# Softmax-weighted 7x7 dynamic convolution followed by a batch-normalised bottleneck block

A Trainium2 kernel in raw Bass, and a series of changes to it. Each change is traced through the code, then its result is given.

The kernel splits each of four 64x64 images into four 32x32 parity grids and runs them as 16 pipelined steps, with `LAG` = 3 draining steps at the end. In one step the tensor engine convolves grid `s`, sums and transposes logits and transposes softmax weights for `p1`, and multiplies transposed pixels `xT` with banded weights `band` for `p2`, while `p3` is finished. Operands are split into high and low parts: the scalar engine writes the high part, the vector engine or Pool the low part, and in `mm3` three products rebuild the precision. Every queue runs its own program, and counting semaphores order them: `Step.count` gives the target for a per-step number of increments and `Step.dma` the same in units of 16. After the steps, stored `x1` and `y1` are loaded again for the normalised convolutions and the residual output.

## The inputs

The reference program's inputs, by name, type and shape:

~~~text
x: float32 [4, 256, 64, 64]
L0_conv_w1: float32 [128, 256, 7, 7]
L0_conv_b1: float32 [128]
L0_conv_w2: float32 [49, 128, 1, 1]
L0_conv_b2: float32 [49]
L1_conv_w1: float32 [64, 256, 1, 1]
L1_conv_g1: float32 [64]
L1_conv_b1: float32 [64]
L1_conv_w2: float32 [64, 64, 3, 3]
L1_conv_g2: float32 [64]
L1_conv_b2: float32 [64]
L1_conv_w3: float32 [256, 64, 1, 1]
L1_conv_g3: float32 [256]
L1_conv_b3: float32 [256]
~~~

## The kernel

This version passes the check below. Parts that the changes do not touch are left out, as marked.

~~~python
from contextlib import ExitStack
import numpy as np
import concourse.bass as bass
from concourse import mybir
F32 = mybir.dt.float32
F32R = mybir.dt.float32r
U32 = mybir.dt.uint32
ALU = mybir.AluOpType
ACT = mybir.ActivationFunctionType
AX_X = mybir.AxisListType.X
P = 128
B, C, H, W = 4, 256, 64, 64
CB = C // P
K = 7
KK = K * K
MID0 = 128
SH, SW = H // 2, W // 2
SPX = SH * SW
HALF = SPX // 2
HR = SH // 2
PAD = K // 2
PW = SW + 2 * PAD
PH = SH + 2 * PAD
PLANE = PH * PW
UPLANES = K * (PLANE - 1) + PW
PLANES = (2 * K - 1) * UPLANES
UK = K * KK
MB = 115
MS = [MB, MB, UK - 2 * MB]
NT = SH // 4
WIN = 4 + 2 * PAD
JV = WIN * K
MID1 = 64
STEPS = 4 * B
EPS = 1e-5
SELB = KK
SELW = SELB + MB + KK
LAG = 3
def window(h, t):
    return max(4 * t - PAD, HR * h), min(4 * t + 4 + PAD, HR * h + HR)
TILES = [[t for t in range(NT) if window(h, t)[0] < window(h, t)[1]] for h in range(2)]
UNITS = [(h, t) for h in range(2) for t in TILES[h]]
def build(nc, x, w1, b1, w2, b2, v1, g1, c1, v2, g2, c2, v3, g3, c3, out):
    attn_planes = nc.dram_tensor("attn_planes", (2, PLANES), F32, kind="Internal").ap()
    x1_dram = nc.dram_tensor("x1_dram", (STEPS, CB, P, SPX), F32, kind="Internal").ap()
    y1_dram = nc.dram_tensor("y1_dram", (STEPS, MID1, SPX), F32, kind="Internal").ap()
    top = ExitStack()
    with top:
        def sem(name):
            return top.enter_context(nc.semaphore(name))
        def sb(stack, name, shape, dt=F32):
            return stack.enter_context(nc.sbuf_tensor(name, shape, dt))
        ps = top.enter_context(nc.psum_tensor("ps", [P, 8, 512], F32))
# ... lines 54 to 95 left out
        band_lo = sb(l0b, "band_lo", [P, 4, WIN, SW], F32R)
        x1 = sb(l0b, "x1", [P, CB, 2, HALF])
        x1_hi = sb(l0b, "x1_hi", [P, CB, 2, HALF], F32R)
        x1_lo = sb(l0b, "x1_lo", [P, CB, 2, HALF], F32R)
# ... lines 100 to 116 left out
        l1a = ExitStack()
        h1_hi = sb(l1a, "h1_hi", [P, 2, 4, SH + 2, SW + 2], F32R)
        h1_lo = sb(l1a, "h1_lo", [P, 2, 4, SH + 2, SW + 2], F32R)
        l1a.close()
        l1b = ExitStack()
        x1in = sb(l1b, "x1in", [P, 2, 4, SPX])
        outs = sb(l1b, "outs", [P, 2, H, W])
        l1b.close()
        l1.close()
        zeroed, consts, masked, sel_ready = sem("zeroed"), sem("consts"), sem("masked"), sem("sel_ready")
        small_loaded, bn_loaded, w1_loaded = sem("small_loaded"), sem("bn_loaded"), [sem("w1_loaded0"), sem("w1_loaded1")]
        planes_zero = sem("planes_zero")
        prep_pe, prep_dve = sem("prep_pe"), sem("prep_dve")
        weff_done, whi_done, wlo_done = sem("weff_done"), sem("whi_done"), sem("wlo_done")
        x_loaded, xs_hi_done, xs_lo_done = sem("x_loaded"), sem("xs_hi_done"), sem("xs_lo_done")
        group_done, r_hi_done, r_lo_done = sem("group_done"), sem("r_hi_done"), sem("r_lo_done")
        usum_done, logits_done, lt_done = sem("usum_done"), sem("logits_done"), sem("lt_done")
        max_done, sub_done, exp_done = sem("max_done"), sem("sub_done"), sem("exp_done")
        norm_done, probs_done = sem("norm_done"), sem("probs_done")
        at_done, attn_done, attn_stored, attn_loaded = sem("at_done"), sem("attn_done"), sem("attn_stored"), sem("attn_loaded")
        bt_done, band_step, band_hi_done, band_lo_done = sem("bt_done"), sem("band_step"), sem("band_hi_done"), sem("band_lo_done")
        xq_loaded = [sem("xq_loaded0"), sem("xq_loaded1")]
        xt_done, xT_hi_done, xT_lo_done = sem("xt_done"), sem("xT_hi_done"), sem("xT_lo_done")
        unit_done, x1_hi_done, x1_done, x1_lo_done = sem("unit_done"), sem("x1_hi_done"), sem("x1_done"), sem("x1_lo_done")
        y_done, yhalf_done, y1_done = sem("y_done"), sem("yhalf_done"), sem("y1_done")
        x1_stored, y1_stored = [sem("x1_stored0"), sem("x1_stored1")], sem("y1_stored")
        y_loaded, borders, vt_done, v_hi_done, v_lo_done = sem("y_loaded"), sem("borders"), sem("vt_done"), sem("v_hi_done"), sem("v_lo_done")
        y_stat = sem("y_stat")
        dve_gate, pe_gate, sp_gate = sem("dve_gate"), sem("pe_gate"), sem("sp_gate")
        bn_dve, bn_pe, bn_act = sem("bn_dve"), sem("bn_pe"), sem("bn_act")
        relu1, h1_hi_done, h1_lo_done = sem("relu1"), sem("h1_hi_done"), sem("h1_lo_done")
        relu2, h2_hi_done, h2_lo_done = sem("relu2"), sem("h2_hi_done"), sem("h2_lo_done")
        c2_done, c2_copied, c2_stat = sem("c2_done"), sem("c2_copied"), sem("c2_stat")
        c3_done, c3_stat = sem("c3_done"), sem("c3_stat")
        f_done, f_added, f_out = sem("f_done"), sem("f_added"), sem("f_out")
        x1_back = [sem("x1_back0"), sem("x1_back1")]
        out_stored = [sem("out_stored0"), sem("out_stored1")]
        class Step:
            def __init__(self, n, q, back=0):
                self.n, self.q, self.back = n, q, back
                self.k = q - back
                self.b = self.k % 2
                self.a = (self.k // 2) % 2
            def live(self, ago=0):
                return not isinstance(self.n, int) or 0 <= 4 * self.n + self.k - ago < STEPS
            def count(self, per_step, i):
                return self.n * (4 * per_step) + (self.k * per_step + i + 1)
            def dma(self, per_step, i):
                return self.n * (64 * per_step) + 16 * (self.k * per_step + i + 1)
            def index(self):
                return self.n * 4 + self.k
            def image(self):
                return self.n + self.k // 4
            def ago(self, m):
                return Step(self.n, self.q, self.back + m)
        def each_step(eng, step):
            for q in range(4):
                step(0, q)
            with eng.Fori(1, B) as n:
                for q in range(4):
                    step(n, q)
            for q in range(LAG):
                step(B, q)
        def main_live(n):
            return not isinstance(n, int) or n < B
        block = top.enter_context(nc.Block())
        def store_out(sp, u):
            n2, g, cb = u // 4, (u // 2) % 2, u % 2
            for h in range(2):
                sp.wait_ge(f_out, 8 * u + 4 * h + 4)
                sp.dma_start(out[2 * g + n2, cb * P:(cb + 1) * P, 32 * h:32 * h + 32, :],
                             outs[:, u % 2, 32 * h:32 * h + 32, :]).then_inc(out_stored[u % 2], 16)
        def load_rows(sp, dst, n, a, done, r0=0, r1=SH):
            for cb in range(CB):
                src = x[n, cb * P:(cb + 1) * P].rearrange("p (r a) w -> p r a w", a=2)[:, r0:r1, a, :]
                sp.dma_start(dst[:, cb, r0:r1, :], src).then_inc(done, 16)
        def last_unit(t):
            return max(i for i, (h, tt) in enumerate(UNITS) if tt == t)
        def wait_slot(eng, p, t):
            if t >= 4:
                eng.wait_ge(unit_done, p.count(len(UNITS), last_unit(t - 4)))
            elif p.live(1):
                eng.wait_ge(unit_done, p.ago(1).count(len(UNITS), last_unit(t + 4)))
        @block.sync
        def _(sp):
# ... lines 202 to 236 left out
            def step(n, q):
                s, p1, p2, p3 = (Step(n, q, d) for d in range(4))
                at3, at2, following = p3.index(), p2.index(), (n + 1) % B
                if not isinstance(n, int):
                    at3, at2 = sp.snap(at3), sp.snap(at2)
                    following = sp.snap(following) if q == 2 else None
                if p3.live():
                    sp.wait_ge(x1_done, p3.count(4, 3))
                    store_x1(at3, 1)
                if q % 2 == 0 and main_live(n):
                    sp.wait_ge(xs_hi_done, s.count(2, 3))
                    sp.wait_ge(xs_lo_done, s.count(2, 3))
                    if q == 0:
                        load_rows(sp, xraw, n, 1, x_loaded)
                    else:
                        load_rows(sp, xraw, following, 0, x_loaded)
                if q % 2 == 1 and main_live(n):
                    load_xq(n, s, p2, 0)
                if p3.live():
                    sp.wait_ge(y1_done, p3.count(2, 1))
                    sp.dma_start(y1_dram[at3], y1[:, :, :].rearrange("m h e -> m (h e)")).then_inc(y1_stored, 16)
                if p1.live():
                    sp.wait_ge(attn_done, p1.count(2, 1))
                    sp.sem_inc(sp_gate, 1)
                    if p1.live(2):
                        sp.wait_ge(attn_loaded, p1.ago(2).dma(NT, NT - 1))
                    sp.dma_start(bass.AP(tensor=attn_planes.tensor, offset=p1.b * PLANES + PAD * UPLANES,
                                         ap=[[UPLANES, K], [PLANE, K], [1, PLANE]]),
                                 attn_pad[:, :, :].rearrange("k r c -> k (r c)")).then_inc(attn_stored, 16)
                if p2.live():
                    sp.wait_ge(x1_done, p2.count(4, 1))
                    store_x1(at2, 0)
                if p1.live():
                    sp.wait_ge(attn_stored, p1.dma(1, 0))
                    sp.sem_inc(sp_gate, 1)
                    if p1.live(1):
                        sp.wait_ge(bt_done, p2.count(2, 1))
                    for t in range(NT):
                        src = bass.AP(tensor=attn_planes.tensor,
                                      offset=p1.b * PLANES + (4 * t + WIN - 1) * PW + 2 * PAD,
                                      ap=[[PLANE - 1, JV], [UPLANES, 4], [1, SW]])
                        sp.dma_start(attn_jv[:, t, :], src).then_inc(attn_loaded, 16)
                if q % 2 == 1 and main_live(n):
                    load_xq(n, s, p2, 1)
            def store_x1(at, h):
                sp.dma_start(x1_dram[at][:, :, h * HALF:(h + 1) * HALF].rearrange("b p e -> p b e"),
                             x1[:, :, h, :]).then_inc(x1_stored[h], 16)
            def load_xq(n, s, p2, half):
                if p2.live():
                    sp.wait_ge(xt_done, p2.count(4, 1 if half == 0 else 3))
                    sp.sem_inc(sp_gate, 1)
                else:
                    sp.wait_ge(group_done, 1)
                load_rows(sp, xq, n, s.a, xq_loaded[half], half * HR, half * HR + HR)
            each_step(sp, step)
            sp.wait_ge(y1_stored, 16 * STEPS)
            for h in range(2):
                sp.wait_ge(x1_stored[h], 16 * STEPS)
            for i in range(8):
                for g in range(2):
                    sp.dma_start(y[64 * g:64 * g + 64, i, :], y1_dram[8 * g + i]).then_inc(y_loaded, 16)
            sp.wait_ge(c2_done, 16)
            for u in range(8):
                n2, g, cb = u // 4, (u // 2) % 2, u % 2
                if u >= 2:
                    sp.wait_ge(f_out, 8 * (u - 1))
                s0 = 8 * g + 4 * n2
                sp.dma_start(x1in[:, u % 2, :, :], x1_dram[s0:s0 + 4, cb].rearrange("s p e -> p s e")
                             ).then_inc(x1_back[u % 2], 16)
                if u >= 1:
                    store_out(sp, u - 1)
            store_out(sp, 7)
            for k in range(2):
                sp.wait_ge(out_stored[k], 16 * 8)
        @block.gpsimd
        def _(pool):
            pool.memset(zeros[:, :], 0.0).then_inc(zeroed, 1)
            for t in (ident[:, :], gavg[:, :], self32[:, :], mask[:, :, :]):
                pool.memset(t, 0.0).then_inc(consts, 1)
            for t in (xs_hi, xs_lo):
                for b in range(2):
                    for c0 in (0, PAD + SW):
                        pool.memset(t[:, b, :, :, c0:c0 + PAD].bitcast(F32), 0.0).then_inc(consts, 1)
            pool.memset(band[:, :, :, :], 0.0).then_inc(consts, 1)
            pool.memset(attn_pad[:, :, :], 0.0).then_inc(consts, 1)
            pool.wait_ge(consts, 14)
            puts = [(ident[:, :], 1.0, 0, [[-1, P]], 1), (gavg[:, :], 0.5, 0, [[-1, P]], 1),
                    (self32[:, :], 1.0, -SELB, [[1, SELW]], -1)]
            puts += [(mask[32 * g:32 * g + 32, :, :], 1.0, -PAD, [[1, K], [1, SW]], -1) for g in range(4)]
            puts += [(gavg[:, :], 0.5, d, [[-1, P]], 1) for d in (64, -64)]
            for i, (t, value, base, pattern, per_partition) in enumerate(puts):
                if i:
                    pool.wait_ge(masked, i)
                pool.affine_select(out=t, in_=t, compare_op=ALU.not_equal, fill=value, base=base, pattern=pattern,
                                   channel_multiplier=per_partition).then_inc(masked, 1)
            pool.wait_ge(masked, len(puts))
            def split_lo(s):
                for kb in range(CB):
                    pool.wait_ge(xs_hi_done, s.count(2, kb))
                    pool.tensor_tensor(xs_lo[:, s.b, kb, :, PAD:PAD + SW], xraw[:, kb, :, s.b::2],
                                       xs_hi[:, s.b, kb, :, PAD:PAD + SW].bitcast(F32), ALU.subtract
                                       ).then_inc(xs_lo_done, 1)
            split_lo(Step(0, 0))
            def step(n, q):
                s, p1, p2, p3 = (Step(n, q, d) for d in range(4))
                nxt = Step(n, q, -1)
                for t in range(NT):
                    if p2.live():
                        pool.wait_ge(band_hi_done, p2.count(NT, t))
                        wait_slot(pool, p2, t)
                        pool.tensor_tensor(band_lo[:, t % 4, :, :], band[:, t % 2, :, :],
                                           band_hi[:, t % 4, :, :].bitcast(F32), ALU.subtract
                                           ).then_inc(band_lo_done, 1)
                    if t == 1 and main_live(n):
                        if s.live(1):
                            pool.wait_ge(group_done, p1.count(6, 5))
                        split_lo(nxt)
            each_step(pool, step)
            pool.wait_ge(y1_done, 2 * STEPS)
            pool.wait_ge(unit_done, len(UNITS) * STEPS)
            for h in range(2):
                pool.wait_ge(x1_stored[h], 16 * STEPS)
            pool.wait_ge(y1_stored, 16 * STEPS)
            for t in (h1_hi, h1_lo):
                for e in (0, SH + 1):
                    pool.memset(t[:, :, :, e, :].bitcast(F32), 0.0).then_inc(borders, 1)
                    pool.memset(t[:, :, :, 1:SH + 1, e:e + 1].bitcast(F32), 0.0).then_inc(borders, 1)
            for t in (v2_hi, v2_lo, v3_hi, v3_lo):
                pool.memset(t[:, :, :].bitcast(F32), 0.0).then_inc(borders, 1)
        @block.scalar
        def _(act):
            def copy(dst, src):
                return act.activation(dst, src, ACT.Copy)
            act.wait_ge(prep_pe, 3)
            for kb in range(CB):
                copy(v1pack[:, kb, 0:MID1], psT[:, kb * MID1:(kb + 1) * MID1]).then_inc(whi_done, 1)
            act.wait_ge(masked, 7)
            copy(sel[:, :], self32[:, :]).then_inc(sel_ready, 1)
            act.wait_ge(consts, 14)
            def split_hi(s, which):
                for kb in which:
                    copy(xs_hi[:, s.b, kb, :, PAD:PAD + SW], xraw[:, kb, :, s.b::2]).then_inc(xs_hi_done, 1)
            act.wait_ge(x_loaded, 32)
            split_hi(Step(0, 0), range(CB))
            for i in range(CB * K):
                kb, v = i // K, i % K
                act.wait_ge(weff_done, i + 1)
                copy(w_hi[:, kb, v, :], psR[i % 2][:, 0:UK]).then_inc(whi_done, 1)
            def step(n, q):
                s, p1, p2, p3 = (Step(n, q, d) for d in range(4))
                nxt = Step(n, q, -1)
                def x_out(p, h):
                    for cb in range(CB):
                        if cb == 0:
                            act.wait_ge(unit_done, p.count(len(UNITS), 4 if h == 0 else 9))
                            if p.live(1):
                                act.wait_ge(y_done, p.ago(1).count(2, h))
                        copy(x1_hi[:, cb, h, :], psX[cb]).then_inc(x1_hi_done, 1)
                    if p.live(1):
                        act.wait_ge(x1_stored[h], p.ago(1).dma(1, 0))
                    for cb in range(CB):
                        copy(x1[:, cb, h, :], psX[cb]).then_inc(x1_done, 1)
                def logit(h):
                    act.wait_ge(usum_done, p1.count(2, h))
                    if p1.live(1) and h == 0:
                        act.wait_ge(lt_done, p2.count(1, 0))
                    act.activation(logits[:, h * HALF:(h + 1) * HALF], (psU if h == 0 else psT)[0:KK, :],
                                   ACT.Identity, bias=beff[:, 0:1]).then_inc(logits_done, 1)
                def xT(pair):
                    t = 2 * pair
                    act.wait_ge(xt_done, p2.count(4, pair))
                    wait_slot(act, p2, t + 1)
                    copy(xT_hi[:, t % 4:t % 4 + 2, :], psXT.rearrange("p (t c) -> p t c", c=C)).then_inc(xT_hi_done, 1)
                def bandhi(t):
                    act.wait_ge(band_step, p2.count(NT * K, t * K + K - 1))
                    wait_slot(act, p2, t)
                    copy(band_hi[:, t % 4, :, :], band[:, t % 2, :, :]).then_inc(band_hi_done, 1)
                def rhi(g):
                    h, m = g // 3, g % 3
                    act.wait_ge(group_done, s.count(6, g))
                    if p1.live():
                        act.wait_ge(usum_done, p1.count(2, 1))
                    copy(r_hi[0:MS[m], m, h * HALF:(h + 1) * HALF], psR[g % 2][0:MS[m], :]).then_inc(r_hi_done, 1)
                def attn(h):
                    act.wait_ge(at_done, p1.count(2, h))
                    if h == 0 and p1.live(1):
                        act.wait_ge(attn_stored, p2.dma(1, 0))
                    src = (psT if h == 0 else psU)[0:KK, :].rearrange("k (r c) -> k r c", c=SW)
                    copy(attn_pad[:, PAD + HR * h:PAD + HR * (h + 1), PAD:PAD + SW], src).then_inc(attn_done, 1)
                def yhalf(p, h):
                    act.wait_ge(y_done, p.count(2, h))
                    if h == 1 or p.live(1):
                        act.wait_ge(y1_done, p.count(2, h) - 1)
                    copy(y1half[:, :], psU[MID1:P, :]).then_inc(yhalf_done, 1)
                main, two, one, three = main_live(n), p2.live(), p1.live(), p3.live()
                if three:
                    x_out(p3, 1)
                if two:
                    xT(0)
                if one:
                    logit(0)
                if two:
                    bandhi(0)
                if one:
                    logit(1)
                if main:
                    rhi(0)
                if two:
                    bandhi(1), xT(1)
                if main:
                    if p1.live():
                        act.wait_ge(group_done, p1.count(6, 5))
                    if q % 2 == 1:
                        act.wait_ge(x_loaded, n * 64 + 32 * ((q + 1) // 2 + 1))
                    split_hi(nxt, [0])
                if two:
                    bandhi(2)
                if main:
                    rhi(1)
                    split_hi(nxt, [1])
                if one:
                    act.wait_ge(sub_done, p1.count(1, 0))
                    act.activation(expo[:, :, :], expo[:, :, :], ACT.Exp).then_inc(exp_done, 1)
                if three:
                    yhalf(p3, 1)
                if two:
                    bandhi(3), xT(2)
                if one:
                    attn(0)
                if two:
                    bandhi(4)
                if main:
                    rhi(2)
                if one:
                    attn(1)
                if two:
                    bandhi(5)
                    x_out(p2, 0)
                if main:
                    rhi(3)
                if two:
                    bandhi(6)
                    xT(3)
                    yhalf(p2, 0)
                if main:
                    rhi(4)
                if two:
                    bandhi(7)
                if main:
                    rhi(5)
            each_step(act, step)
            act.wait_ge(borders, 12)
# ... lines 489 to 498 left out
            def root(i, k):
                act.wait_ge(bn_dve, k)
                act.activation(mv[:, 8:10], mv[:, 6:8], ACT.Sqrt).then_inc(bn_act, 1)
# ... lines 502 to 522 left out
            for u in range(8):
                cb = u % 2
                for k in range(8):
                    h, a, b = k // 4, (k // 2) % 2, k % 2
                    act.wait_ge(f_added, 8 * u + k + 1)
                    if u >= 2 and k % 4 == 0:
                        act.wait_ge(out_stored[u % 2], 16 * (2 * (u // 2 - 1) + 2))
                    act.activation(outs[:, u % 2, 32 * h + a:32 * h + 32:2, b::2],
# ... lines 531 to 533 left out
        def _(pe):
            def mm3(dst, l_hi, l_lo, r_hi_, r_lo_, first, last, **kw):
                pe.matmul(dst, l_hi, r_hi_, start=first, stop=False, **kw)
                pe.matmul(dst, l_hi, r_lo_, start=False, stop=False, **kw)
                return pe.matmul(dst, l_lo, r_hi_, start=False, stop=last, **kw)
# ... lines 539 to 559 left out
            def step(n, q):
# ... lines 561 to 581 left out
                def usum(h):
                    if h == 0:
                        pe.wait_ge(r_hi_done, p1.count(6, 5))
                        pe.wait_ge(r_lo_done, p1.count(6, 5))
                        if p1.live(2):
                            pe.wait_ge(y1_done, p3.count(2, 0))
                    elif p1.live(1):
                        pe.wait_ge(attn_done, p2.count(2, 0))
                    bank = psU if h == 0 else psT
                    order = [PAD] + [u for u in range(K) if u != PAD]
                    parts = [(u, m) for u in order for m in range(3)
                             if KK * u < MB * m + MS[m] and KK * (u + 1) > MB * m]
                    for i, (u, m) in enumerate(parts):
                        lo, hi = max(HR * h, PAD - u), min(HR * h + HR, SH + PAD - u)
                        at = SELB - (MB * m - KK * u)
                        for j, r in enumerate((r_hi, r_lo)):
                            mm = pe.matmul(bank[0:KK, (lo - HR * h) * SW:(hi - HR * h) * SW], sel[0:MS[m], at:at + KK],
                                           r[0:MS[m], m, (lo + u - PAD) * SW:(hi + u - PAD) * SW],
                                           start=(i == 0 and j == 0), stop=(i == len(parts) - 1 and j == 1),
                                           skip_group_check=True)
                    mm.then_inc(usum_done, 1)
                def logits_T():
                    pe.wait_ge(logits_done, p1.count(2, 1))
                    pe.sem_inc(pe_gate, 1)
                    for t in range(NT):
                        mm = pe.transpose(psT[:, t * KK:(t + 1) * KK], logits[:, t * P:(t + 1) * P], ident[0:KK, 0:KK])
                    mm.then_inc(lt_done, 1)
                def attn_T(h):
                    bank = psT if h == 0 else psU
                    pe.wait_ge(probs_done, p1.count(1, 0))
                    if h == 1 and p3.live():
                        pe.wait_ge(y1_done, p3.count(2, 1))
                    pe.sem_inc(pe_gate, 1)
                    for t in range(4):
                        mm = pe.transpose(bank[0:KK, t * P:(t + 1) * P], probs[:, 4 * h + t, :], ident[:, :])
                    mm.then_inc(at_done, 1)
                def band_T(last):
                    if not last:
                        pe.wait_ge(attn_loaded, p2.dma(NT, NT - 1))
                        if p2.live(1):
                            pe.wait_ge(band_step, p3.count(NT * K, (NT - 1) * K - 1))
                        for t in range(NT - 1):
                            mm = pe.transpose(psB[:, t * JV:(t + 1) * JV], attn_jv[:, t, :], ident[0:JV, 0:JV])
                    else:
                        pe.wait_ge(xT_lo_done, p2.count(4, 2))
                        mm = pe.transpose(psXT[:, 0:JV], attn_jv[:, NT - 1, :], ident[0:JV, 0:JV])
                    mm.then_inc(bt_done, 1)
                def x_T(pair):
                    if pair % 2 == 0:
                        pe.wait_ge(xq_loaded[pair // 2], n * 64 + 32 * ((q - 2) // 2 + 1))
                    if pair == 3:
                        pe.wait_ge(band_step, p2.count(NT * K, NT * K - 1))
                    elif pair:
                        pe.wait_ge(xT_lo_done, p2.count(4, pair - 1))
                    elif p2.live(1):
                        pe.wait_ge(xT_lo_done, p3.count(4, 3))
                    for t in range(2):
                        r = 4 * (2 * pair + t)
                        for kb in range(CB):
                            mm = pe.transpose(psXT[:, t * C + kb * P:t * C + (kb + 1) * P],
                                              xq[:, kb, r:r + 4, p2.b::2], ident[:, :])
                    mm.then_inc(xt_done, 1)
                def unit(i):
                    h, t = UNITS[i]
                    first = t == TILES[h][0]
                    if first:
                        if h == 1:
                            pe.wait_ge(x1_lo_done, p2.count(4, 1))
                            pe.wait_ge(x1_done, p2.count(4, 1))
                        elif p2.live(1):
                            pe.wait_ge(x1_lo_done, p3.count(4, 3))
                            pe.wait_ge(x1_done, p3.count(4, 3))
                    pe.wait_ge(band_lo_done, p2.count(NT, t))
                    pe.wait_ge(xT_lo_done, p2.count(4, t // 2))
                    lo, hi = window(h, t)
                    win = slice(lo - (4 * t - PAD), hi - (4 * t - PAD))
                    for cb in range(CB):
                        cols = slice(cb * P, (cb + 1) * P)
                        mm = mm3(psX[cb][:, (lo - HR * h) * SW:(hi - HR * h) * SW],
                                 xT_hi[:, t % 4, cols], xT_lo[:, t % 4, cols],
                                 band_hi[:, t % 4, win, :], band_lo[:, t % 4, win, :],
                                 first, t == TILES[h][-1], skip_group_check=True)
                    mm.then_inc(unit_done, 1)
                def proj(p, h):
                    pe.wait_ge(x1_lo_done, p.count(4, 2 * h + 1))
                    if h == 1:
                        if Step(n, q, 1).live():
                            pe.wait_ge(logits_done, p1.count(2, 0))
                    elif p1.live():
                        pe.wait_ge(attn_done, p1.count(2, 1))
                    if h == 1 or p.live(1):
                        pe.wait_ge(y1_done, p.count(2, h) - 1)
                    for cb in range(CB):
                        for j, r in enumerate((x1_hi, x1_lo)):
                            mm = pe.matmul(psU, v1pack[:, cb, :], r[:, cb, h, :],
                                           start=(cb == 0 and j == 0), stop=(cb == CB - 1 and j == 1))
                    mm.then_inc(y_done, 1)
                main, two, one, three = main_live(n), p2.live(), p1.live(), p3.live()
                for slot in range(12):
                    if main:
                        conv(slot // 2, slot % 2)
                    if one and slot in (0, 1):
                        usum(slot)
                    if two and slot == 0:
                        band_T(False)
                    if two and slot in (0, 2, 4, 8):
                        x_T((0, 2, 4, 8).index(slot))
                    if one and slot == 2:
                        logits_T()
                    if three and slot == 3:
                        proj(p3, 1)
                    if one and slot in (4, 5):
                        attn_T(slot - 4)
                    if two and slot == 6:
                        band_T(True)
                    if two and 1 <= slot <= 5:
                        unit(slot - 1)
                    if two and 7 <= slot <= 11:
                        unit(slot - 2)
                    if two and slot == 8:
                        proj(p2, 0)
            each_step(pe, step)
            pe.wait_ge(bn_loaded, 16 * 16)
            pe.wait_ge(y1_done, 2 * STEPS)
            for t in range(9):
                if t == 8:
                    pe.wait_ge(v_lo_done, 2)
                pe.transpose(ps[:, t % 8, 0:MID1], v2raw[:, :, t::9], ident[0:MID1, 0:MID1]).then_inc(vt_done, 1)
            for cb in range(CB):
                pe.wait_ge(v_lo_done, 2 * (2 + cb))
                pe.transpose(ps[:, 1 + cb, 0:P], v3raw[:, cb, :, :], ident[:, :]).then_inc(vt_done, 1)
            def average(k, col):
                pe.wait_ge(bn_dve, k)
                pe.matmul(ps[:, 7, 0:1], gavg[:, :], mv[:, col:col + 1], start=True, stop=True).then_inc(bn_pe, 1)
            average(BN1_MEAN, 0)
            average(BN1_VAR, 4)
            pe.wait_ge(v_lo_done, 22)
            pe.wait_ge(v_hi_done, 22)
            pe.wait_ge(borders, 12)
            for k in range(16):
                sub, h = k // 2, k % 2
                n2, a, b = sub // 4, (sub // 2) % 2, sub % 2
# ... lines 724 to 737 left out
            def last(k, cb, g, sub, h):
                return mm3(ps[:, k % 8, :], v3_hi[:, g, cb * P:(cb + 1) * P], v3_lo[:, g, cb * P:(cb + 1) * P],
                           h2_hi[:, sub, h * HALF:(h + 1) * HALF], h2_lo[:, sub, h * HALF:(h + 1) * HALF], True, True)
# ... lines 741 to 756 left out
        def _(dve):
            def minus(dst, a, b):
                return dve.tensor_tensor(dst, a, b, ALU.subtract)
# ... lines 760 to 774 left out
            def step(n, q):
                s, p1, p2, p3 = (Step(n, q, d) for d in range(4))
                def x_out(p, h):
                    if p.live(1):
                        dve.wait_ge(y_done, p.ago(1).count(2, h))
                    for cb in range(CB):
                        dve.wait_ge(x1_done, p.count(4, 2 * h + cb))
                        minus(x1_lo[:, cb, h, :], psX[cb], x1_hi[:, cb, h, :].bitcast(F32)).then_inc(x1_lo_done, 1)
                def xT(pair):
                    slots = slice(2 * pair % 4, 2 * pair % 4 + 2)
                    dve.wait_ge(xT_hi_done, p2.count(4, pair))
                    wait_slot(dve, p2, 2 * pair + 1)
                    minus(xT_lo[:, slots, :], psXT.rearrange("p (t c) -> p t c", c=C), xT_hi[:, slots, :].bitcast(F32)
                          ).then_inc(xT_lo_done, 1)
                def build_band(t):
                    dve.wait_ge(bt_done, p2.count(2, t // (NT - 1)))
                    if t >= 2:
                        dve.wait_ge(band_lo_done, p2.count(NT, t - 2))
                    elif p2.live(1):
                        dve.wait_ge(band_lo_done, p3.count(NT, t + 6))
                    w = (psB[:, t * JV:(t + 1) * JV] if t < NT - 1 else psXT[:, 0:JV]).rearrange("p (j v) -> p j v", v=K)[:, ::-1, :]
                    for v in range(K):
                        if v or t or p2.live(1):
                            dve.wait_ge(band_step, p2.count(NT * K, t * K + v) - 1)
                        dve.sem_inc(dve_gate, 1)
                        dve.copy_predicated(band[:, t % 2, :, :],
                                            mask[:, v:v + 1, :].bitcast(U32).to_broadcast([P, WIN, SW]),
                                            w[:, :, v:v + 1].to_broadcast([P, WIN, SW])).then_inc(band_step, 1)
                def rlo(g):
                    h, m = g // 3, g % 3
                    part = slice(h * HALF, (h + 1) * HALF)
                    dve.wait_ge(r_hi_done, s.count(6, g))
                    minus(r_lo[0:MS[m], m, part], psR[g % 2][0:MS[m], :], r_hi[0:MS[m], m, part].bitcast(F32)
                          ).then_inc(r_lo_done, 1)
                def softmax_top():
                    dve.wait_ge(lt_done, p1.count(1, 0))
                    lt = psT[:, 0:NT * KK].rearrange("p (t k) -> p t k", k=KK)
                    dve.tensor_reduce(smx[:, 0, :], lt, AX_X, ALU.max).then_inc(max_done, 1)
                    dve.wait_ge(max_done, p1.count(1, 0))
                    if p1.live(1):
                        dve.wait_ge(probs_done, p2.count(1, 0))
                    minus(expo[:, :, :], lt, smx[:, 0, :].unsqueeze(2).to_broadcast([P, NT, KK])).then_inc(sub_done, 1)
                def softmax_end():
                    dve.wait_ge(exp_done, p1.count(1, 0))
                    dve.tensor_reduce(smx[:, 1, :], expo[:, :, :], AX_X, ALU.add).then_inc(norm_done, 1)
                    dve.wait_ge(norm_done, p1.count(2, 0))
                    dve.reciprocal(smx[:, 2, :], smx[:, 1, :]).then_inc(norm_done, 1)
                    dve.wait_ge(norm_done, p1.count(2, 1))
                    if p1.live(1):
                        dve.wait_ge(at_done, p2.count(2, 1))
                    dve.tensor_tensor(probs[:, :, :], expo[:, :, :],
                                      smx[:, 2, :].unsqueeze(2).to_broadcast([P, NT, KK]), ALU.mult
                                      ).then_inc(probs_done, 1)
                def y_out(p, h):
                    dve.wait_ge(yhalf_done, p.count(2, h))
                    if p.live(1):
                        dve.wait_ge(y1_stored, p.ago(1).dma(1, 0))
                    dve.tensor_tensor(y1[:, h, :], psU[0:MID1, :], y1half[:, :], ALU.add).then_inc(y1_done, 1)
                main, two, one, three = main_live(n), p2.live(), p1.live(), p3.live()
                if three:
                    x_out(p3, 1)
                if two:
                    xT(0), build_band(0), build_band(1)
                if main:
                    rlo(0)
                if two:
                    xT(1)
                if one:
                    softmax_top()
                if two:
                    build_band(2)
                if main:
                    rlo(1)
                if one:
                    softmax_end()
                if three:
                    y_out(p3, 1)
                if two:
                    build_band(3), xT(2), build_band(4)
                if main:
                    rlo(2)
                if two:
                    build_band(5)
                    x_out(p2, 0)
                    build_band(6)
                if main:
                    rlo(3)
                if two:
                    build_band(7), xT(3)
                    y_out(p2, 0)
                if main:
                    rlo(4)
                if main:
                    rlo(5)
            each_step(dve, step)
            dve.wait_ge(borders, 12)
            for t in range(9):
                for g in range(2):
                    rows = slice(64 * g, 64 * g + 64)
                    dve.wait_ge(v_hi_done, 2 * t + g + 1)
                    minus(v2_lo[rows, t, rows], ps[rows, t % 8, 0:MID1], v2_hi[rows, t, rows].bitcast(F32)
                          ).then_inc(v_lo_done, 1)
            for cb in range(CB):
                for g in range(2):
# ... lines 879 to 883 left out
            def link(op):
                done[0] += 1
                op.then_inc(bn_dve, 1)
                dve.wait_ge(bn_dve, done[0])
            def affine(i, width, var, mean, gamma, beta, roots):
                link(dve.tensor_scalar(mv[:, 6:8], var, EPS, None, ALU.add))
                dve.wait_ge(bn_act, roots)
                sc, sh = scale[:, i:i + width], shift[:, i:i + width]
                link(dve.reciprocal(mv[:, 10:12], mv[:, 8:10]))
                link(dve.tensor_tensor(sc, mv[:, 10:10 + width], gamma, ALU.mult))
                link(dve.tensor_tensor(mv[:, 12:12 + width], mean, sc, ALU.mult))
                link(dve.tensor_tensor(sh, beta, mv[:, 12:12 + width], ALU.subtract))
            def norm(i, pes):
                link(dve.bn_aggr(mv[:, 0:2], stats[:, :, :].rearrange("p k e -> p (k e)")))
                dve.wait_ge(bn_pe, pes)
                link(dve.tensor_copy(mv[:, 2:3], ps[:, 7, 0:1]))
                link(dve.tensor_tensor(mv[:, 3:4], mv[:, 0:1], mv[:, 2:3], ALU.subtract))
                link(dve.scalar_tensor_tensor(out=mv[:, 4:5], in0=mv[:, 3:4], scalar=mv[:, 3:4], in1=mv[:, 1:2],
                                              op0=ALU.mult, op1=ALU.add))
                dve.wait_ge(bn_pe, pes + 1)
                link(dve.tensor_copy(mv[:, 5:6], ps[:, 7, 0:1]))
                affine(i, 1, mv[:, 5:6].to_broadcast([P, 2]), mv[:, 2:3], bn[:, 2 * i:2 * i + 1],
                       bn[:, 2 * i + 1:2 * i + 2], i + 1)
# ... lines 907 to 943 left out
_INS = ["x", "L0_conv_w1", "L0_conv_b1", "L0_conv_w2", "L0_conv_b2", "L1_conv_w1", "L1_conv_g1", "L1_conv_b1",
        "L1_conv_w2", "L1_conv_g2", "L1_conv_b2", "L1_conv_w3", "L1_conv_g3", "L1_conv_b3"]
def kernel(**inputs):
# ... lines 947 to 950 left out
    for name in _INS:
        a = np.ascontiguousarray(inputs[name])
        arrays[f"in_{name}"] = a
        args.append(nc.dram_tensor(f"in_{name}", a.shape, mybir.dt.from_np(a.dtype), kind="ExternalInput").ap())
    args.append(nc.dram_tensor("out_0", (B, C, H, W), F32, kind="ExternalOutput").ap())
# ... lines 956 to 959 left out
~~~

## The check

Each version is built for the chip and then run in the instruction-level simulator with its race detector on. The run must end, and the outputs must be finite and agree with the reference within bounds. A version can fail by a data race (a PSUM bank conflict among them), a semaphore race, a deadlock, NaN or inf, wrong values, a read of memory that it has not written, or a refusal by the build. The simulator fills memory that was never written with NaN and refuses most reads of bytes that still belong to an earlier tile.

## Change 1, to the kernel above

~~~diff
--- before.py
+++ after.py
@@ -684,18 +684,18 @@
                         usum(slot)
                     if two and slot == 0:
                         band_T(False)
-                    if two and slot in (0, 2, 4, 8):
-                        x_T((0, 2, 4, 8).index(slot))
+                    if two and slot in (0, 2, 4, 9):
+                        x_T((0, 2, 4, 9).index(slot))
                     if one and slot == 2:
                         logits_T()
                     if three and slot == 3:
                         proj(p3, 1)
                     if one and slot in (4, 5):
                         attn_T(slot - 4)
-                    if two and slot == 6:
+                    if two and slot == 5:
                         band_T(True)
-                    if two and 1 <= slot <= 5:
-                        unit(slot - 1)
+                    if two and 2 <= slot <= 6:
+                        unit(slot - 2)
                     if two and 7 <= slot <= 11:
                         unit(slot - 2)
                     if two and slot == 8:
~~~

In the tensor engine's slot schedule, the change moves `x_T(3)` from slot 8 to 9, `band_T(True)` from 6 to 5, and the first five `unit` calls one slot later. Two things are to be checked: whether `psXT` is fully read before `band_T(True)` and `x_T(3)` overwrite it, and whether every `unit_done` count awaited through `wait_slot` is reachable without later tensor-engine work.

`x_T(2)` fills `psXT` in slot 4, and `band_T(True)` in slot 5 first waits for `xT_lo_done` at `p2.count(4, 2)`. The vector engine adds that third increment after its own read of `psXT`, and it has waited for `xT_hi_done`, so the scalar copy is finished too. The new contents, `psXT[:, 0:JV]`, are read by `build_band(7)`. `x_T(3)` in slot 9 waits for `band_step` at `p2.count(NT * K, NT * K - 1)`, all 56 predicated copies. Each overwrite follows the last read.

`UNITS` holds tiles 0 to 4, then 3 to 7. For `t` of 4, 5, 6 and 7, `wait_slot` asks for 1, 2, 3 and 6 units of this step; for smaller `t` it asks for units of the previous step. Pair 2 needs units 0 and 1, now in slots 2 and 3, ahead of `band_T(True)`. Pair 3 needs `unit(5)` of slot 7, ahead of slot 9. `build_band(7)` needs `band_lo_done` at 6, whose slot asks for 2 units, and follows the vector `x_out(p2, 0)`, whose scalar counterpart asks for 5: `unit(4)` is in slot 6. `proj(p2, 0)` in slot 8, now ahead of `x_T(3)`, waits for results of `x_out(p2, 0)`, `attn(1)` and `y_out(p3, 1)`, which stand ahead of `xT(3)` on their queues. No count depends on later tensor work.

Verdict: it passes the check.

Result: the version passed the check.

## Change 2, to the kernel above

~~~diff
--- before.py
+++ after.py
@@ -684,8 +684,8 @@
                         usum(slot)
                     if two and slot == 0:
                         band_T(False)
-                    if two and slot in (0, 2, 4, 8):
-                        x_T((0, 2, 4, 8).index(slot))
+                    if two and slot in (0, 2, 4, 9):
+                        x_T((0, 2, 4, 9).index(slot))
                     if one and slot == 2:
                         logits_T()
                     if three and slot == 3:
~~~

The change moves `x_T(3)` on the tensor engine from slot 8 to slot 9, so that it is issued after `proj(p2, 0)` instead of before it. Two things are to be checked: whether the waits in `proj(p2, 0)` can be met without `x_T(3)` having been issued, and whether pair 3 reaches `xT_hi` and `xT_lo` before the units that read it, without a cycle of waits.

`proj(p2, 0)` waits for `x1_lo_done` at `p.count(4, 1)`, for `attn_done` at `p1.count(2, 1)` and for `y1_done` at `p.count(2, h) - 1`. The first comes from the vector engine's `x_out(p2, 0)`, fed by the scalar `x_out(p2, 0)`, which asks for five units; `unit(4)` is in slot 5. The scalar `attn(1)` and the vector `y_out(p3, 1)` supply the others. All of these stand ahead of `xT(3)` on their queues, so none needs the fourth `xt_done`.

`x_T(3)` waits for 56 `band_step` increments. `build_band(7)` needs `band_T(True)` from slot 6 and `band_lo_done` at 6, for which Pool's `wait_slot` asks for two units. Both `xT(3)` calls ask for six units, through `unit(5)` of slot 7, the last reader of tile 3 in slots 2:4.

Pair 3 holds tiles 6 and 7, read by `unit(8)` and `unit(9)` in slots 10 and 11 after `xT_lo_done` at `p2.count(4, 3)`. `unit(6)` and `unit(7)` read tiles 4 and 5, of pair 2. The dependencies run from earlier slots to later ones and close no circle.

Verdict: it passes the check.

Result: the version passed the check.

## Change 3, to the kernel above

~~~diff
--- before.py
+++ after.py
@@ -834,11 +834,11 @@
                 if three:
                     x_out(p3, 1)
                 if two:
-                    xT(0), build_band(0), build_band(1)
+                    xT(0), build_band(0), xT(1), xT(2), build_band(1)
                 if main:
                     rlo(0)
                 if two:
-                    xT(1)
+                    xT(3)
                 if one:
                     softmax_top()
                 if two:
@@ -850,7 +850,7 @@
                 if three:
                     y_out(p3, 1)
                 if two:
-                    build_band(3), xT(2), build_band(4)
+                    build_band(3), xT(4), build_band(4)
                 if main:
                     rlo(2)
                 if two:
~~~

On the vector engine the change puts `xT(1)` and `xT(2)` between `build_band(0)` and `build_band(1)`, and replaces the later `xT(1)` and `xT(2)` with `xT(3)` and `xT(4)`. Two things are to be checked: whether `xT_lo_done` rises by exactly four per step, as its waiters count, and whether each `xT_hi_done` target is reachable with only the `build_band` calls issued before it.

`x_T`, `band_T(True)` and `unit` wait for `xT_lo_done` at `p2.count(4, ...)`, which assumes four increments per step. The vector engine's calls are now `xT(0)`, `xT(1)`, `xT(2)`, `xT(3)`, `xT(4)` and `xT(3)`, so a complete step adds six. That count is wrong, but the extra calls stand behind the `xT(1)` that blocks first.

In the first step with `p2` live, `xT(0)` and `build_band(0)` leave `xT_hi_done` at 1 and `band_step` at 7. The next vector call, `xT(1)`, waits for `xT_hi_done` at 2. The scalar engine issues `bandhi(1)` before its own `xT(1)`, and `bandhi(1)` waits for `band_step` at `p2.count(NT * K, t * K + K - 1)`, which is 14.

The missing seven increments are those of `build_band(1)`, which the vector engine issues after `xT(1)` and `xT(2)`. DVE waits for the second scalar copy, ACT for the second band, and the second band stands behind DVE's wait. The moved `xT(2)` would block as well, since its scalar copy follows `bandhi(3)`, but `xT(1)` stands ahead of it.

Verdict: it deadlocks.

Result: the version deadlocked.

~~~text
DeadlockException: Deadlock detected!
simulate(): machine quiescent with 11 timeline(s) still parked — deadlock:
  Core 0: ACT waits for DVE, DVE waits for ACT.
  The program has branches, so an instruction said to be still to come may never run.
  Core 0: ACT is stuck at I-1081 (Activation, kernel.py:369): band_step (Sem133) is 7 and must be >= 14. DVE I-7302 (CopyPredicated, kernel.py:800) would add 1, but comes 4 instructions after I-7295, where DVE is stuck; 440 more instructions would add to it.
  Core 0: DVE is stuck at I-7295 (TensorTensor, kernel.py:759): xT_hi_done (Sem139) is 1 and must be >= 2. ACT I-1083 (Activation, kernel.py:369) would add 1, but comes 1 instruction after I-1081, where ACT is stuck; 30 more instructions would add to it.
[cut]
~~~
